# A change to a kernel

A Trainium2 kernel in raw Bass. Each change is traced through the code before it is run; then its result is given, and at the end why.

## The inputs

The reference program's inputs, by name, type and shape:

~~~text
x: float32 [16, 128, 256]
ctx_1024: float32 [16, 128, 256]
L0_xattn_wq: float32 [256, 256]
L0_xattn_wk: float32 [256, 256]
L0_xattn_wv: float32 [256, 256]
L0_xattn_wo: float32 [256, 256]
L0_ffn_w_gate: float32 [768, 256]
L0_ffn_w_up: float32 [768, 256]
L0_ffn_w_down: float32 [256, 768]
L1_xattn_Wq: float32 [256, 256]
L1_xattn_bq: float32 [256]
L1_xattn_Wk: float32 [256, 256]
L1_xattn_bk: float32 [256]
L1_xattn_Wv: float32 [256, 256]
L1_xattn_bv: float32 [256]
L1_xattn_Wo: float32 [256, 256]
L1_xattn_bo: float32 [256]
L1_ffn_norm_gamma: float32 [256]
L1_ffn_slot_norm_gamma: float32 [256]
L1_ffn_slot_embeds: float32 [8, 128, 256]
L1_ffn_w1: float32 [8, 256, 1024]
L1_ffn_b1: float32 [8, 1024]
L1_ffn_w2: float32 [8, 1024, 256]
L1_ffn_b2: float32 [8, 256]
L2_xattn_Wq: float32 [256, 256]
L2_xattn_bq: float32 [256]
L2_xattn_Wk: float32 [256, 256]
L2_xattn_bk: float32 [256]
L2_xattn_Wv: float32 [256, 256]
L2_xattn_bv: float32 [256]
L2_xattn_Wo: float32 [256, 256]
L2_xattn_bo: float32 [256]
L2_ffn_W_r: float32 [256, 256]
L2_ffn_W_k: float32 [256, 256]
L2_ffn_W_v: float32 [256, 256]
L2_ffn_mu_r: float32 [256]
L2_ffn_mu_k: float32 [256]
L3_xattn_Wq: float32 [256, 256]
L3_xattn_bq: float32 [256]
L3_xattn_Wk: float32 [256, 256]
L3_xattn_bk: float32 [256]
L3_xattn_Wv: float32 [256, 256]
L3_xattn_bv: float32 [256]
L3_xattn_Wo: float32 [256, 256]
L3_xattn_bo: float32 [256]
L3_ffn_W1: float32 [8, 256, 1024]
L3_ffn_b1: float32 [8, 1024]
L3_ffn_W2: float32 [8, 1024, 256]
L3_ffn_b2: float32 [8, 256]
L3_ffn_Wr: float32 [256, 8]
L3_ffn_br: float32 [8]
~~~

## The kernel

This version passes the check below. Parts that the changes do not touch are left out, as marked.

~~~python
from contextlib import ExitStack
import numpy as np
import concourse.bass as bass
from concourse import mybir
F32 = mybir.dt.float32
BF16 = mybir.dt.bfloat16
F16 = mybir.dt.float16
U32 = mybir.dt.uint32
I32 = mybir.dt.int32
I16 = mybir.dt.int16
ALU = mybir.AluOpType
ACT = mybir.ActivationFunctionType
AX = mybir.AxisListType
RMAX = bass.bass_isa.ReduceOp.max
B, L, D = 16, 128, 256
P = 128
C = D // P
H, DH = 16, 16
HC = H // C
LN_EPS = 1e-5
WINDOW = 64
PAIRS = B // 2 - 1
G4 = B // 4
E = 8
# ... lines 25 to 28 left out
def enough(eng, sem, value):
    if not isinstance(value, int) or value > 0:
        eng.wait_ge(sem, value)
class Links:
    def __init__(self, eng, sem, per, n):
        self.eng, self.sem, self.per, self.base, self.k = eng, sem, per, n * per, 0
# ... lines 35 to 38 left out
    def done(self):
        assert self.k == self.per, (self.k, self.per)
class Tiles:
    def __init__(self, nc, ctx, name):
        self.nc, self.ctx, self.name = nc, ctx, name
# ... lines 44 to 48 left out
    def sb(self, name, shape, dt=F32):
        return self.ctx.enter_context(self.nc.sbuf_tensor(f"{self.name}_{name}", shape, dt))
    def ps(self, name, shape, dt=F32):
        return self.ctx.enter_context(self.nc.psum_tensor(f"{self.name}_{name}", shape, dt))
    def sem(self, name):
        self.sems.append(self.nc.alloc_semaphore(name=f"{self.name}_{name}"))
        return self.sems[-1]
def walk(eng, step):
    step(0, 0, True, True)
    step(1, 1, True, True)
    with eng.Fori(1, PAIRS) as j:
        step(2 * j, 0, True, True)
        step(2 * j + 1, 1, True, True)
    step(B - 2, 0, True, False)
    step(B - 1, 1, False, False)
def batch_stats(dve, X, stats, n):
    return dve.bn_stats(stats[:, n, :], X[:, n, :])
RSQRT_MAGIC = float(0x5F3759DF)
NEWTON_STEPS = 3
def layernorm_begin(dve, t):
    link = Links(dve, t.ln_link, 4 + 3 * NEWTON_STEPS, 0)
    for n in range(B):
        last = dve.bn_aggr(t.meanvar[:, n, :], t.stats[:, n, :])
# ... lines 72 to 75 left out
    for _ in range(NEWTON_STEPS):
# ... lines 77 to 80 left out
def layernorm_apply(dve, t, n, parity):
    enough(dve, t.xn_used, n - 1)
    dve.tensor_scalar(t.xn[:, parity, :], t.X[:, n, :], t.meanvar[:, n, 0:1], t.rstd[:, n, :],
                      ALU.subtract, ALU.mult).then_inc(t.xn_ready, 1)
def layernorm_tiles(t, env):
    t.X, t.stats = env.X, env.stats
    t.meanvar = t.sb("meanvar", [P, B, 2])
    t.ln_var = t.sb("ln_var", [P, B, 1])
    t.ln_half = t.sb("ln_half", [P, B, 1], I32)
    t.ln_tmp = t.sb("ln_tmp", [P, B, 1])
    t.rstd = t.sb("rstd", [P, B, 1])
    t.xn = t.sb("xn", [P, 2, D])
    t.ln_link = t.sem("ln_link")
    t.xn_ready = t.sem("xn_ready")
def add_to_x(dve, t, n, change, change_made, added):
    link = Links(dve, t.add_link, 1, n)
    dve.wait_ge(change_made, n + 1)
    link(dve.tensor_tensor(t.X[:, n, :], t.X[:, n, :], change, ALU.add))
    link.done()
    batch_stats(dve, t.X, t.stats, n).then_inc(added, 1)
def load_context(sp, t, n, parity):
    enough(sp, t.ctx_used, n - 1)
    sp.dma_start(t.ctx_in[:, parity, :], t.ctx_dram[n]).then_inc(t.ctx_ready[parity], 16)
def context_tiles(t, ctx_dram):
    t.ctx_dram = ctx_dram
    t.ctx_in = t.sb("ctx_in", [P, 2, D])
    t.ctx_ready = [t.sem(f"ctx_ready{i}") for i in range(2)]
def context_count(n, parity):
    return 8 * (n - parity) + 16
TOKENS = 256
HALVES = TOKENS // P
NTILES = (2 * B * L + E * (TOKENS - 1)) // TOKENS
# ... lines 113 to 352 stand in the diff
RING = 6
JOBS = G4 * C
def ring_bank(first, r):
    return (first + r) % RING
def attention(nc, env, layer, windowed=False, rotary=False):
    K, W = env.consts, env.attention_inputs[layer]
    SCALE = float(DH) ** -0.5
    with ExitStack() as ctx:
        t = Tiles(nc, ctx, f"at{layer}")
        layernorm_tiles(t, env)
        NB = 2
        wT = t.sb("wT", [P, 4, C, D])
        ident = t.sb("ident", [P, P])
        ident_b = t.sb("ident_b", [P, P], BF16)
        slot_of_row = t.sb("slot_of_row", [P, HR])
        slot_sel = t.sb("slot_sel", [P, HR, P], BF16)
        parity_of_row = t.sb("parity_of_row", [P, 2])
        bias_cols = t.sb("bias_cols", [P, NB, C])
        bq_parity = t.sb("bq_parity", [P, 2, C])
        bo = t.sb("bo", [P, D])
        bv = t.sb("bv", [P, D])
        xn = t.sb("xn_ring", [P, 4, D])
        xT = t.sb("xT", [P, C, B, L])
        ctxT = t.sb("ctxT", [P, C, B, L])
# ... lines 377 to 386 left out
        ps = t.ps("ps", [P, 8, 512])
# ... lines 388 to 391 left out
        consts_in = t.sem("consts_in")
        w_in = [t.sem(f"w_in{i}") for i in range(4)]
        ctx_in = [t.sem(f"ctx_in{g}") for g in range(G4)]
# ... lines 395 to 398 left out
        v_made, v_ready = t.sem("v_made"), t.sem("v_ready")
# ... lines 400 to 406 left out
        out_made, out_added = t.sem("out_made"), t.sem("out_added")
# ... lines 408 to 419 left out
        CONSTS = 16 * (len(consts) + 3)
# ... lines 421 to 423 left out
        block = ctx.enter_context(nc.Block())
# ... lines 425 to 429 left out
        def _(sp):
            def load_weight(i):
                sp.dma_start(wT[:, i], W["w"][i].rearrange("(c p) n -> p c n", p=P)).then_inc(w_in[i], 16)
            def load_context(g):
                sp.dma_start(ctxT[:, :, 4 * g:4 * g + 4], env.ctxT[:, :, 4 * g:4 * g + 4]).then_inc(ctx_in[g], 16)
# ... lines 435 to 438 left out
            for tile, name in consts:
                sp.dma_start(tile[:], K[name]).then_inc(consts_in, 16)
            sp.dma_start(bo[:], W["bo"].unsqueeze(0).to_broadcast([P, D])).then_inc(consts_in, 16)
            sp.dma_start(bv[:], W["bv"].unsqueeze(0).to_broadcast([P, D])).then_inc(consts_in, 16)
# ... lines 443 to 447 left out
        def _(pe):
            def project(job, weight, source, o, g):
                cols = slice(o * P, (o + 1) * P)
                pe.wait_ge(w_in[weight], 16)
                for k in range(C):
                    last = pe.matmul(ps[:, job % 2 if rotary else job % 4], wT[:, weight, k, cols],
                                     source[:, k, 4 * g:4 * g + 4].rearrange("p b l -> p (b l)"),
                                     start=k == 0, stop=k == C - 1)
                last.then_inc(proj_made, 1)
            def project_keys(g, o):
                job = C * g + o
                pe.wait_ge(ctx_in[g], 16)
# ... lines 460 to 476 left out
            def project_values(n):
# ... lines 478 to 481 left out
                last.then_inc(v_made, 1)
            def turn_x(n):
                pe.wait_ge(t.xn_ready, n + 1)
# ... lines 485 to 488 left out
            def add_window(first, banks):
                half = P // 2
                for r in banks:
                    for part in range(2):
                        rows = slice(half * part, half * part + half)
# ... lines 494 to 498 left out
            def maxima(n):
                first = max_banks(n)
                if n == 0:
                    pe.wait_ge(proj_out, 2 * JOBS)
                    pe.wait_ge(v_ready, B)
# ... lines 504 to 507 left out
                for j in range(HR):
                    for r in range(R):
                        rows = slice(32 * r, 32 * r + 32)
# ... lines 511 to 517 left out
            def scores(n):
# ... lines 519 to 524 left out
                for c in range(C):
                    for r in range(R):
                        rows = slice(32 * r, 32 * r + 32)
# ... lines 528 to 530 left out
            def shift(n):
                first = shift_banks(n)
                pe.wait_ge(maxT_ready, n + 1)
                for j in range(HR):
                    for r in range(R):
                        rows = slice(32 * r, 32 * r + 32)
# ... lines 537 to 560 left out
            def output(n):
                pe.wait_ge(attT_ready, n + 1)
                pe.wait_ge(maxT_ready, min(n + 4, B))
                for c in range(C):
                    last = pe.matmul(ps_a[:, 1], attT[:, c], wT[:, WO, c], start=c == 0, stop=c == C - 1)
                last.then_inc(out_made, 1)
# ... lines 567 to 607 left out
        def _(act):
# ... lines 609 to 639 left out
            def exponentials(n, pair):
                act.wait_ge(shifted, n + 1)
                enough(act, pv_made, n - 1)
                at = ring_bank(shift_banks(n), 2 * pair)
# ... lines 644 to 686 left out
        def _(dve):
# ... lines 688 to 720 left out
            def values_out(n):
                dve.wait_ge(v_made, n + 1)
                dve.tensor_tensor(v1[:, n, :, :, 0:DH], ps[:, 4 + n % 2, 0:D].rearrange("p (j r d) -> p j r d", j=HR, r=R),
                                  bv[:].rearrange("p (j r d) -> p j r d", j=HR, r=R), ALU.add).then_inc(v_ready, 1)
            def maxima(n, pair):
                dve.wait_ge(max_made, n + 1)
                enough(dve, max_turned, n)
                at = ring_bank(max_banks(n), 2 * pair)
# ... lines 729 to 777 left out
        def _(pool):
            for half in range(2):
                pool.memset(v1[:, half * B // 2:(half + 1) * B // 2, :, :, DH:], 1.0).then_inc(ones_made, 1)
def windowed_attention(nc, env):
    attention(nc, env, 1, windowed=True)
# ... lines 783 to 785 left out
    attention(nc, env, 3, rotary=True)
# ... lines 787 to 791 left out
    t.xn_used = t.x_turned
def turn_x(pe, t, ident):
    def step(n, parity, one_ahead, two_ahead):
        pe.wait_ge(t.xn_ready, n + 1)
        enough(pe, t.xT_ready, n - 1)
        for c in range(C):
            last = pe.transpose(t.ps_x[:, parity, c * P:(c + 1) * P], t.xn[:, parity, c * P:(c + 1) * P], ident[:])
        last.then_inc(t.x_turned, 1)
    walk(pe, step)
def turned_x_out(act, t, high=None):
    def step(n, parity, one_ahead, two_ahead):
        act.wait_ge(t.x_turned, n + 1)
        if high is not None:
            act.activation(high[:, :, n, :], t.ps_x[:, parity, 0:D].rearrange("p (c l) -> p c l", c=C), ACT.Copy)
        act.activation(t.xT[:, :, n, :], t.ps_x[:, parity, 0:D].rearrange("p (c l) -> p c l", c=C),
                       ACT.Copy).then_inc(t.xT_ready, 1)
    walk(act, step)
def receptance_ffn(nc, env):
    A, K = env.inputs, env.consts
# ... lines 811 to 813 left out
        t.add_link = t.sem("add_link")
        w_raw = t.sb("w_raw", [P, 3, C, D])
        wT = t.sb("wT", [P, 3, C, D])
        ident = t.sb("ident", [P, P])
# ... lines 818 to 827 left out
        ps_r, ps_k, ps_v = (t.ps(f"ps_{n}", [P, D]) for n in "rkv")
        consts_in, weights_in = t.sem("consts_in"), t.sem("weights_in")
# ... lines 830 to 833 left out
        v_made, change_made, out_added = t.sem("v_made"), t.sem("change_made"), t.sem("out_added")
        t.xn_used = turned
        block = ctx.enter_context(nc.Block())
        @block.sync
        def _(sp):
            for i, name in enumerate(("W_r", "W_k", "W_v")):
                sp.dma_start(w_raw[:, i], A[f"L2_ffn_{name}"].rearrange("(c p) n -> p c n", p=P)).then_inc(weights_in, 16)
            sp.dma_start(ident[:], K["ident"]).then_inc(consts_in, 16)
            for i, name in enumerate(("mu_r", "mu_k")):
                sp.dma_start(mu[:, i], A[f"L2_ffn_{name}"].rearrange("(c p) -> p c", p=P),
                             allow_slow_non_contiguous=True).then_inc(consts_in, 16)
# ... lines 845 to 881 left out
            def step(n, parity, one_ahead, two_ahead):
                value(n, parity)
                if two_ahead:
                    turn(n + 2, parity)
                if one_ahead:
                    receptance_and_key(n + 1, 1 - parity)
# ... lines 888 to 911 left out
            def step(n, parity, one_ahead, two_ahead):
                if two_ahead:
                    x_out(n + 2, parity)
                if one_ahead:
                    key_and_gate_out(n + 1, 1 - parity)
# ... lines 917 to 944 left out
            def step(n, parity, one_ahead, two_ahead):
                key(n, parity)
                if two_ahead:
                    layernorm_apply(dve, t, n + 2, parity)
                if one_ahead:
                    mix(n + 1, 1 - parity)
                add_output(n, parity)
# ... lines 952 to 963 left out
def quantised_ffn(nc, env):
    A, K = env.inputs, env.consts
    QMAX, WQMAX, SIG_STEPS = 2.0 ** 15 - 1, 7.0, 65536.0
    PAIRS_EACH = 2 * FC
    with ExitStack() as ctx:
        t = Tiles(nc, ctx, "qf")
        layernorm_tiles(t, env)
        X = env.X
        ident = t.sb("ident", [P, P])
        xn = t.sb("xn_ring", [P, 4, D])
# ... lines 974 to 997 left out
        ps = t.ps("ps", [P, 6, 512])
        ps_out = t.ps("ps_out", [P, 2, 512])
# ... lines 1000 to 1002 left out
        consts_in, made_consts = t.sem("consts_in"), t.sem("made_consts")
# ... lines 1004 to 1014 left out
        out_made, x_added, out_added = t.sem("out_made"), t.sem("x_added"), t.sem("out_added")
        block = ctx.enter_context(nc.Block())
# ... lines 1017 to 1026 left out
        def _(sp):
            sp.dma_start(ident[:], K["ident"]).then_inc(consts_in, 16)
            for i in TURNED:
                w = A[f"L0_ffn_{('w_up', 'w_gate', 'w_down')[i]}"]
                sp.dma_start(raw[i].rearrange("p (c n) -> p c n", n=w.shape[1]),
                             w.rearrange("(c p) n -> p c n", p=P)).then_inc(weights_in[i], 16)
# ... lines 1033 to 1084 left out
            def output(n):
                pe.wait_ge(prodT_ready, n + 1)
                enough(pe, out_added, n - 1)
                for c in range(FC):
                    for a, (x, w) in enumerate(SPLIT):
                        last = pe.matmul(ps_out[:, n % 2, 0:D], prodT[:, n % 2, x, c * L:(c + 1) * L], w_outT[:, w, c],
                                         start=(c, a) == (0, 0), stop=(c, a) == (FC - 1, 2))
                last.then_inc(out_made, 1)
# ... lines 1093 to 1335 left out
    A, K = env.inputs, env.consts
    WB, XB = 3, 3
    HALF = PART // 2
# ... lines 1339 to 1341 left out
        xn = t.sb("xn_all", [P, B, D])
        xrow = t.sb("xrow", [P, B, 2, D], F16)
        xT = t.sb("xT", [P, 2, C, P])
        ident = t.sb("ident", [P, P])
        ident_h = t.sb("ident_h", [P, P], F16)
        iota = t.sb("iota", [P, P])
# ... lines 1348 to 1355 left out
        top = t.sb("top", [P, B, 8])
# ... lines 1357 to 1360 left out
        hit = t.sb("hit", [P, 2, B, E])
# ... lines 1362 to 1378 left out
        pair = t.sb("pair", [P, NQ])
# ... lines 1380 to 1403 left out
        consts_in, made_consts = t.sem("consts_in"), t.sem("made_consts")
# ... lines 1405 to 1420 left out
        block = ctx.enter_context(nc.Block())
        CONSTS = 16 * 7
# ... lines 1423 to 1729 left out
    for _ in range(NEWTON_STEPS):
# ... lines 1731 to 1737 left out
def slot_ffn(nc, env):
    A, K = env.inputs, env.consts
    ES = E * P
    NT = len(ROWS)
    with ExitStack() as ctx:
        t = Tiles(nc, ctx, "sl")
        X, stats = env.X, env.stats
        meanvar = t.sb("meanvar", [P, B, 2])
# ... lines 1746 to 1749 left out
        ident = t.sb("ident", [P, P])
# ... lines 1751 to 1763 left out
        xn = t.sb("xn", [P, B // 2, D])
# ... lines 1765 to 1795 left out
        ps_out = t.ps("ps_out", [P, 512])
        ps_rows = [b.bitcast(F16)[:, 0:2 * D] for b in (ps_h[:, 0], ps_h[:, 1], ps_out[:])]
        ps_rmax = ps_out[:].bitcast(BF16)[:, 0:P]
        slots_in, consts_in, b2_in, made_consts, cleared = (t.sem(n) for n in ("slots_in", "consts_in", "b2_in", "made_consts", "cleared"))
# ... lines 1800 to 1813 left out
        eo_made, result_ready, out_made, out_added = (t.sem(n) for n in ("eo_made", "result_ready", "out_made", "out_added"))
        end_link = t.sem("end_link")
        block = ctx.enter_context(nc.Block())
        CONSTS = 16 * 5
# ... lines 1818 to 1823 left out
        def _(sp):
# ... lines 1825 to 1839 left out
        def _(pe):
            def turn_row(m):
# ... lines 1842 to 1845 left out
                for a in range(2):
                    for c in range(C):
                        at = (a * C + c) * P
# ... lines 1849 to 1965 left out
        def _(act):
# ... lines 1967 to 1994 left out
            def weights(q):
                act.wait_ge(smax_ready, q + 1)
                enough(act, disp_turned, q - 1)
                for b in range(4):
                    act.activation(dispT[:, q % 2, b], ps_lt[:, b], ACT.Exp, bias=neg_smax[:, q % 2, b:b + 1],
                                   accum_out=disp_sum[:, q % 2, b]).then_inc(dispT_made, 1)
# ... lines 2001 to 2059 left out
        def _(pool):
            pool.memset(result_parts[:, :, 0], 1.0).then_inc(cleared, 1)
            pool.memset(result_parts[:, :, 1], 0.0).then_inc(cleared, 1)
            pool.memset(neg_rmax[:], 0.0).then_inc(cleared, 1)
            pool.wait_ge(squared, E)
            pool.memset(acc[:], 0.0).then_inc(cleared, 1)
        @block.vector
        def _(dve):
            def row(m):
                kind, i = ROWS[m]
                if kind == "x":
                    if i >= B // 2:
                        dve.wait_ge(row_split, i - B // 2 + 1)
                    dve.tensor_scalar(xn[:, i % (B // 2)], X[:, i], meanvar[:, i, 0:1], x_scale[:, i],
                                      ALU.subtract, ALU.mult).then_inc(row_ready, 1)
# ... lines 2075 to 2079 left out
            def low_part(m):
# ... lines 2081 to 2083 left out
                dve.tensor_tensor(parts[:, 1], whole, parts[:, 0], ALU.subtract).then_inc(row_split, 1)
            def weights_low(e, chunk):
                dve.wait_ge(w_high, CHUNKS * e + chunk + 1)
                dve.scalar_tensor_tensor(weight_chunk((w1[:, e % 2, 1], w2[:, e % 2, 1]), chunk), weight_chunk((w1_in, w2_in), chunk),
                                         w1_scale[:, chunk:chunk + 1] if chunk < C else W_SCALE,
                                         weight_chunk((w1[:, e % 2, 0], w2[:, e % 2, 0]), chunk),
                                         ALU.mult, ALU.subtract).then_inc(w_split, 1)
# ... lines 2091 to 2103 left out
            def dispatch_out(q):
# ... lines 2105 to 2109 left out
                dve.tensor_tensor(disp[:, q % 2, 1], ps_in[:, 0], disp[:, q % 2, 0], ALU.subtract).then_inc(disp_ready, 1)
            def inputs_rest(q):
                for c in range(C):
                    dve.wait_ge(in_ready, C * q + c + 1)
                    dve.tensor_tensor(slot_inT[:, q % 2, 1, c], ps_in[:, c], slot_inT[:, q % 2, 0, c], ALU.subtract).then_inc(in_split, 1)
            def combine_rest(q):
                dve.wait_ge(comb_high, q + 1)
                dve.tensor_tensor(comb_parts[:, q % 2, 1], combT[:], comb_parts[:, q % 2, 0], ALU.subtract).then_inc(comb_split, 1)
            def rest_of_hidden(q, j):
# ... lines 2119 to 2125 left out
                dve.tensor_tensor(hT[:, 1, j], h[:, j % 2], hT[:, 0, j], ALU.subtract).then_inc(h_split, 1)
            def add(q, b):
                at = 4 * (q % G4) + b
                dve.wait_ge(out_made, 4 * q + b + 1)
                dve.tensor_tensor(acc[:, at], acc[:, at], ps_out[:, 0:D + 1], ALU.add).then_inc(out_added, 1)
            def result_of(q, b):
# ... lines 2132 to 2134 left out
                dve.scalar_tensor_tensor(result[:, b % 2], ps_eo[:, b % 2, 0:D], 1.0 / W_SCALE, b2[:, q // G4],
                                         ALU.mult, ALU.add).then_inc(result_ready, 1)
# ... lines 2137 to 2139 left out
                dve.tensor_tensor(result_parts[:, b % 2, 1, 0:D], result[:, b % 2], result_parts[:, b % 2, 0, 0:D],
                                  ALU.subtract).then_inc(result_split, 1)
# ... lines 2142 to 2153 left out
            dve.wait_ge(consts_in, CONSTS)
            dve.tensor_copy(ident_h[:], ident[:]).then_inc(made_consts, 1)
            dve.tensor_copy(ident_b[:], ident[:]).then_inc(made_consts, 1)
            for m in range(4):
                low_part(m)
            dve.tensor_copy(row_sel[:], ident[:, 0:B].unsqueeze(2).to_broadcast([P, B, P])).then_inc(made_consts, 1)
# ... lines 2160 to 2219 left out
            def invert_sums(first, end):
                dve.wait_ge(out_added, B * (E - 1) + end)
# ... lines 2222 to 2229 left out
            invert_sums(0, 2 * 4)
            for j in range(HJ):
                rest_of_hidden(q, j)
                if j % 2 == 1:
                    finish(j - 1, j + 1)
            add(q - 1, 3)
            invert_sums(2 * 4, 3 * 4)
            for b in range(4):
                result_of(q, b)
                if b in (1, 2):
                    finish(2 * 4 + 2 * (b - 1), 2 * 4 + 2 * b)
            add(q, 3)
            invert_sums(3 * 4, B)
            finish(3 * 4, B)
            link.done()
PHASES = [autocorrelation, quantised_ffn, windowed_attention, slot_ffn, full_attention, receptance_ffn, rotary_attention, routed_ffn]
class Env:
    def __init__(self, inputs, turned, consts, scratch, out, X, stats):
        self.inputs, self.consts, self.out, self.X, self.stats = inputs, consts, out, X, stats
# ... lines 2249 to 2272 stand in the diff
    f8 = np.float64
    tok = np.arange(L, dtype=f8)[:, None]
    freq = np.arange(L // 2, dtype=f8)[None, :]
# ... lines 2276 to 2282 stand in the diff
    even[0] = 1.0 / L
    nyquist[0] = np.cos(np.pi * tok[:, 0]) / L
    idft = np.concatenate([np.concatenate([even, nyquist]), np.concatenate([-odd, odd])], axis=1)
    row = np.arange(P)
    inv_freq = 1.0 / np.float32(10000.0) ** (np.arange(0, DH, 2, dtype=np.float32) / DH)
    position_angle = np.arange(L, dtype=np.float32)[None, :] * inv_freq[row % (DH // 2)][:, None]
    window = np.where(np.abs(row[:, None] - row[None, :]) <= WINDOW, 0.0, HUGE_NEGATIVE)
    tables = {
        "slot_of_row": row[:, None] % 32 == np.arange(HR)[None, :],
        "parity_of_row": row[:, None] // DH % 2 == np.arange(2)[None, :],
        "window": np.concatenate([window[P // 2:, :P // 2], window[:P // 2, P // 2:]]),
        "cosT": np.cos(position_angle),
        "sinT": np.sin(position_angle) * np.where(row[:, None] % DH < DH // 2, -1, 1),
        "dft": dft,
        "idft": idft,
        "iota": np.broadcast_to(np.arange(DH), (P, DH)),
        "row_mod": (row % DH + P)[:, None],
        "head_mask": np.repeat((row[:, None] // DH == np.arange(HC)[None, :]), DH, axis=1),
        "ident": np.eye(P),
        "half_swap": row[:, None] == (row ^ DH // 2)[None, :],
# ... lines 2303 to 2309 left out
def kernel(**inputs):
# ... lines 2311 to 2319 left out
    ctxT = dram("ctxT", array["ctx_1024"].reshape(B, L, C, P).transpose(3, 2, 0, 1))
    by_slot = (np.arange(H).reshape(C, R, 2).transpose(0, 2, 1).reshape(H, 1) * DH + np.arange(DH)).reshape(D)
    attention_inputs = {}
    for layer in (1, 2, 3):
# ... lines 2324 to 2326 left out
        rows = [bias["q"], bias["k"]]
# ... lines 2328 to 2341 left out
~~~

## The check

Each version is built for the chip and then run in the instruction-level simulator with its race detector on. The run must end, and the outputs must be finite and agree with the reference within bounds. A version can fail by a data race, a semaphore race, a deadlock, NaN or inf, wrong values, a read of memory that it has not written, or a refusal by the build. The simulator fills memory that was never written with NaN and refuses most reads of bytes that still belong to an earlier tile.

## Change 1, to the kernel above

~~~diff
--- before.py
+++ after.py
@@ -113,240 +113,316 @@
 NQ = NTILES * HALVES
 TILE_SHIFT = 8
 PART = C * HID
+def layernorm_part(dve, t, nth, lo, hi):
+    link = Links(dve, t.ln_link, 4 + 3 * NEWTON_STEPS, nth)
+    at = slice(lo, hi)
+    for n in range(lo, hi):
+        last = dve.bn_aggr(t.meanvar[:, n, :], t.stats[:, n, :])
+    link(last)
+    link(dve.tensor_scalar(t.ln_var[:, at], t.meanvar[:, at, 1:2], LN_EPS, None, ALU.add))
+    link(dve.tensor_scalar(t.ln_half[:, at], t.ln_var[:, at].bitcast(I32), 1, None, ALU.logical_shift_right))
+    link(dve.tensor_scalar(t.rstd[:, at].bitcast(I32), t.ln_half[:, at], -1.0, RSQRT_MAGIC, ALU.mult, ALU.add))
+    for _ in range(NEWTON_STEPS):
+        link(dve.scalar_tensor_tensor(t.ln_tmp[:, at], t.rstd[:, at], -0.5, t.rstd[:, at], ALU.mult, ALU.mult))
+        link(dve.tensor_tensor(t.ln_tmp[:, at], t.ln_tmp[:, at], t.ln_var[:, at], ALU.mult))
+        link(dve.scalar_tensor_tensor(t.rstd[:, at], t.ln_tmp[:, at], 1.5, t.rstd[:, at], ALU.add, ALU.mult))
+    link.done()
 def autocorrelation(nc, env):
     A, K = env.inputs, env.consts
+    NPAIRS = B // 2
+    TOPS = 2 * C
+    HALF = P // 2
     with ExitStack() as ctx:
         t = Tiles(nc, ctx, "ac")
         layernorm_tiles(t, env)
-        t.add_link = t.sem("add_link")
-        context_tiles(t, A["ctx_1024"])
-        FX = 4 * P
+        X, stats = env.X, env.stats
         wq, wk, wv, wo = (t.sb(f"w{n}", [P, C, D]) for n in "qkvo")
-        dft = t.sb("dft", [P, 3 * P])
+        dft = t.sb("dft", [P, P])
         idft = t.sb("idft", [P, 2, L])
         head_mask = t.sb("head_mask", [P, HC, DH])
         iota = t.sb("iota", [P, DH])
         row_mod = t.sb("row_mod", [P, 1])
-        specT = t.sb("specT", [P, 2, C, FX])
-        qv = t.sb("qv", [P, 2, 2 * D])
-        prod = t.sb("prod", [P, 2, 2, D])
-        corr = t.sb("corr", [P, 2, C, L])
-        top = t.sb("top", [P, C, 8])
-        lag = t.sb("lag", [P, C, 8], U32)
-        src_f = t.sb("src_f", [P, C, 4])
-        src_i = t.sb("src_i", [P, C, 4], I32)
-        src = t.sb("src", [P, C, 4], I32)
-        below = t.sb("below", [P, C, 4])
-        ew = t.sb("ew", [P, C, 4])
-        ew_sum = t.sb("ew_sum", [P, C])
-        ew_inv = t.sb("ew_inv", [P, C])
-        hit = t.sb("hit", [P, C, DH, 4])
-        hit_w = t.sb("hit_w", [P, C, DH, 4])
-        mix = t.sb("mix", [P, C, DH])
-        mix_n = t.sb("mix_n", [P, C, DH])
-        mix_block = t.sb("mix_block", [P, 2, C, HC, DH])
-        mixT = t.sb("mixT", [P, 2, C, P])
-        rolled = t.sb("rolled", [P, 2, 2, DH, H // 2])
         ident = t.sb("ident", [P, P])
-        ps_spec = t.ps("ps_spec", [P, C, FX])
-        ps_qv = t.ps("ps_qv", [P, 2 * D])
+        ctx_all = t.sb("ctx_all", [P, B, D])
+        ctxT = t.sb("ctxT", [P, C, B * L])
+        xn = t.sb("xn_pair", [P, 2, 2, D])
+        specT = t.sb("specT", [P, 2, 2, C, 2, P])
+        q = t.sb("q", [P, 2, 2, D])
+        k_swapped = t.sb("k_swapped", [P, 2, 2, D])
+        v = t.sb("v", [P, 2, C, 2 * L])
+        prod = t.sb("prod", [P, 2, 2, 2, D])
+        corr = t.sb("corr", [P, 2, TOPS, L])
+        top = t.sb("top", [P, TOPS, 8])
+        lag = t.sb("lag", [P, TOPS, 8], U32)
+        src_f = t.sb("src_f", [P, TOPS, 4])
+        src_i = t.sb("src_i", [P, TOPS, 4], I32)
+        src = t.sb("src", [P, TOPS, 4], I32)
+        below = t.sb("below", [P, TOPS, 4])
+        ew = t.sb("ew", [P, TOPS, 4])
+        ew_sum = t.sb("ew_sum", [P, TOPS])
+        ew_inv = t.sb("ew_inv", [P, TOPS])
+        hit = t.sb("hit", [P, TOPS, DH, 4])
+        hit_w = t.sb("hit_w", [P, TOPS, DH, 4])
+        mix = t.sb("mix", [P, TOPS, DH])
+        mix_n = t.sb("mix_n", [P, TOPS, DH])
+        mix_block = t.sb("mix_block", [P, 2, TOPS, HC, DH])
+        mixT = t.sb("mixT", [P, 2, TOPS, P])
+        rolled = t.sb("rolled", [P, 2, 2, 2, DH, H // 2])
+        ps_spec = t.ps("ps_spec", [P, 2, C, 2, P])
+        ps_q = t.ps("ps_q", [P, 2, D])
         ps_k = t.ps("ps_k", [P, 2, D])
-        ps_corr = t.ps("ps_corr", [P, C, L])
-        ps_mixT = t.ps("ps_mixT", [P, C, P])
-        ps_rolled = t.ps("ps_rolled", [P, H // 2, 2, DH])
-        ps_out = t.ps("ps_out", [P, D])
-        consts_in = t.sem("consts_in")
+        ps_v = t.ps("ps_v", [P, C, 2 * L])
+        ps_corr = t.ps("ps_corr", [P, TOPS, L])
+        ps_mix = t.ps("ps_mix", [P, TOPS, P])
+        ps_out = t.ps("ps_out", [P, 2, D])
+        x_in = [t.sem(f"x_in{i}") for i in range(2)]
+        ctx_in = [t.sem(f"ctx_in{g}") for g in range(G4)]
+        ctxT_in = [t.sem(f"ctxT_in{g}") for g in range(G4)]
+        dft_in, qk_in, wv_in, idft_in, mix_in, wo_in = (t.sem(n) for n in ("dft_in", "qk_in", "wv_in", "idft_in", "mix_in", "wo_in"))
         spec_made, spec_ready = t.sem("spec_made"), t.sem("spec_ready")
-        t.xn_used = t.ctx_used = spec_made
-        qkv_made = t.sem("qkv_made")
-        qv_ready = t.sem("qv_ready")
-        prod_ready = t.sem("prod_ready")
+        qk_made, q_ready, swap_ready, prod_ready = (t.sem(n) for n in ("qk_made", "q_ready", "swap_ready", "prod_ready"))
+        v_made, v_ready = t.sem("v_made"), t.sem("v_ready")
         corr_made, corr_ready = t.sem("corr_made"), t.sem("corr_ready")
         top_link = t.sem("top_link")
-        below_ready = t.sem("below_ready")
-        ew_ready = t.sem("ew_ready")
-        mix_ready = t.sem("mix_ready")
+        below_ready, ew_ready, mix_ready = t.sem("below_ready"), t.sem("ew_ready"), t.sem("mix_ready")
         mixT_made, mixT_ready = t.sem("mixT_made"), t.sem("mixT_ready")
         rolled_made, rolled_ready = t.sem("rolled_made"), t.sem("rolled_ready")
-        out_made, out_added = t.sem("out_made"), t.sem("out_added")
+        out_made, x_added = t.sem("out_made"), t.sem("x_added")
         TOP_LINKS = 9
+        MIX_CONSTS = 4 * 16
         block = ctx.enter_context(nc.Block())
         @block.sync
         def _(sp):
-            for w, name in ((wq, "wq"), (wk, "wk"), (wv, "wv"), (wo, "wo")):
-                sp.dma_start(w[:], A[f"L0_xattn_{name}"].rearrange("(c p) n -> p c n", p=P)).then_inc(consts_in, 16)
-            for tile, name in ((dft, "dft"), (iota, "iota"), (row_mod, "row_mod"), (ident, "ident")):
-                sp.dma_start(tile[:], K[name]).then_inc(consts_in, 16)
-            sp.dma_start(idft[:], K["idft"].rearrange("p (a n) -> p a n", a=2)).then_inc(consts_in, 16)
-            sp.dma_start(head_mask[:], K["head_mask"].rearrange("p (a n) -> p a n", a=HC)).then_inc(consts_in, 16)
-            load_context(sp, t, 0, 0)
-            load_context(sp, t, 1, 1)
-            def step(n, parity, one_ahead, two_ahead):
-                if two_ahead:
-                    load_context(sp, t, n + 2, parity)
-            walk(sp, step)
-        CONSTS = 10 * 16
+            def load_ctx(g):
+                sp.dma_start(ctx_all[:, 4 * g:4 * g + 4], A["ctx_1024"][4 * g:4 * g + 4].rearrange("b l d -> l b d")).then_inc(ctx_in[g], 16)
+            def load_ctxT(g):
+                sp.dma_start(ctxT[:, :, g * 512:(g + 1) * 512].rearrange("p c (b l) -> p c b l", l=L),
+                             env.ctxT[:, :, 4 * g:4 * g + 4]).then_inc(ctxT_in[g], 16)
+            def load_weight(w, name, sem):
+                sp.dma_start(w[:], A[f"L0_xattn_{name}"].rearrange("(c p) n -> p c n", p=P)).then_inc(sem, 16)
+            rows = A["x"].rearrange("b l d -> l b d")
+            sp.dma_start(X[:, 0:4], rows[:, 0:4]).then_inc(x_in[0], 16)
+            sp.dma_start(dft[:], K["dft"]).then_inc(dft_in, 16)
+            load_ctx(0)
+            load_weight(wq, "wq", qk_in)
+            load_weight(wk, "wk", qk_in)
+            sp.dma_start(X[:, 4:B], rows[:, 4:B]).then_inc(x_in[1], 16)
+            load_ctxT(0)
+            load_weight(wv, "wv", wv_in)
+            sp.dma_start(idft[:], K["idft"].rearrange("p (a n) -> p a n", a=2)).then_inc(idft_in, 16)
+            for tile, name in ((iota, "iota"), (row_mod, "row_mod"), (ident, "ident")):
+                sp.dma_start(tile[:], K[name]).then_inc(mix_in, 16)
+            sp.dma_start(head_mask[:], K["head_mask"].rearrange("p (a n) -> p a n", a=HC)).then_inc(mix_in, 16)
+            load_weight(wo, "wo", wo_in)
+            for g in range(1, G4):
+                load_ctx(g)
+                load_ctxT(g)
         @block.tensor
         def _(pe):
-            def spectra(n, parity):
-                pe.wait_ge(t.xn_ready, n + 1)
-                pe.wait_ge(t.ctx_ready[parity], context_count(n, parity))
-                enough(pe, spec_ready, n)
-                for c in range(C):
-                    cs = slice(c * P, (c + 1) * P)
-                    pe.matmul(ps_spec[:, c, 0:P], t.xn[:, parity, cs], dft[:, 0:P], start=True, stop=True)
-                    last = pe.matmul(ps_spec[:, c, P:FX], t.ctx_in[:, parity, cs], dft[:], start=True, stop=True)
+            def spectra(j):
+                pe.wait_ge(t.xn_ready, 2 * j + 2)
+                pe.wait_ge(ctx_in[j // 2], 16)
+                enough(pe, spec_ready, j)
+                for b in range(2):
+                    for c in range(C):
+                        cs = slice(c * P, (c + 1) * P)
+                        pe.matmul(ps_spec[:, b, c, 0], xn[:, j % 2, b, cs], dft[:], start=True, stop=True)
+                        last = pe.matmul(ps_spec[:, b, c, 1], ctx_all[:, 2 * j + b, cs], dft[:], start=True, stop=True)
                 last.then_inc(spec_made, 1)
-            def project(n, parity):
-                pe.wait_ge(spec_ready, n + 1)
-                enough(pe, prod_ready, n)
-                for c in range(C):
-                    pe.matmul(ps_qv[:, 0:D], specT[:, parity, c, 0:P], wq[:, c, :], start=c == 0, stop=c == C - 1)
+            def queries_keys(j):
+                pe.wait_ge(spec_ready, j + 1)
+                enough(pe, prod_ready, 2 * j)
+                for b in range(2):
+                    for c in range(C):
+                        pe.matmul(ps_q[:, b], specT[:, j % 2, b, c, 0], wq[:, c], start=c == 0, stop=c == C - 1)
+                for b in range(2):
+                    for c in range(C):
+                        last = pe.matmul(ps_k[:, b], specT[:, j % 2, b, c, 1], wk[:, c], start=c == 0, stop=c == C - 1)
+                last.then_inc(qk_made, 1)
+            def values(j):
+                pe.wait_ge(ctxT_in[j // 2], 16)
+                enough(pe, v_ready, j)
                 for m in range(C):
                     for c in range(C):
-                        pe.matmul(ps_qv[:, D + m * P:D + (m + 1) * P], wv[:, c, m * P:(m + 1) * P],
-                                  specT[:, parity, c, 2 * P:3 * P], start=c == 0, stop=c == C - 1)
-                for a, at in ((0, P), (1, 3 * P)):
+                        last = pe.matmul(ps_v[:, m], wv[:, c, m * P:(m + 1) * P], ctxT[:, c, j * 2 * L:(j + 1) * 2 * L],
+                                         start=c == 0, stop=c == C - 1)
+                last.then_inc(v_made, 1)
+            def correlate(j):
+                pe.wait_ge(prod_ready, 2 * j + 2)
+                enough(pe, corr_ready, j)
+                for b in range(2):
                     for c in range(C):
-                        last = pe.matmul(ps_k[:, a, :], specT[:, parity, c, at:at + P], wk[:, c, :],
-                                         start=c == 0, stop=c == C - 1)
-                last.then_inc(qkv_made, 1)
-            def correlate(n, parity):
-                pe.wait_ge(prod_ready, n + 1)
-                enough(pe, corr_ready, n)
-                for c in range(C):
+                        for a in range(2):
+                            last = pe.matmul(ps_corr[:, b * C + c], prod[:, j % 2, a, b, c * P:(c + 1) * P], idft[:, a],
+                                             start=a == 0, stop=a == 1)
+                last.then_inc(corr_made, 1)
+            def turn_mix(j):
+                pe.wait_ge(mix_ready, j + 1)
+                enough(pe, rolled_ready, 2 * j)
+                for i in range(TOPS):
+                    last = pe.transpose(ps_mix[:, i], mix_block[:, j % 2, i].rearrange("p h d -> p (h d)"), ident[:])
+                last.then_inc(mixT_made, 1)
+            def roll_values(j):
+                pe.wait_ge(mixT_ready, j + 1)
+                pe.wait_ge(v_ready, j + 1)
+                for b in range(2):
+                    for c in range(C):
+                        last = pe.matmul(ps_mix[:, b * C + c], v[:, j % 2, c, b * L:(b + 1) * L], mixT[:, j % 2, b * C + c],
+                                         start=True, stop=True)
+                last.then_inc(rolled_made, 1)
+            def output(j):
+                pe.wait_ge(rolled_ready, 2 * j + 2)
+                enough(pe, x_added, j)
+                for b in range(2):
                     for a in range(2):
-                        last = pe.matmul(ps_corr[:, c, :], prod[:, parity, a, c * P:(c + 1) * P], idft[:, a, :],
+                        last = pe.matmul(ps_out[:, b], rolled[:, j % 2, b, a].rearrange("p d k -> p (d k)"), wo[:, a],
                                          start=a == 0, stop=a == 1)
-                last.then_inc(corr_made, 1)
-            def turn_mix(n, parity):
-                pe.wait_ge(mix_ready, n + 1)
-                enough(pe, mixT_ready, n)
-                for c in range(C):
-                    last = pe.transpose(ps_mixT[:, c, :], mix_block[:, parity, c].rearrange("p h d -> p (h d)"),
-                                        ident[:])
-                last.then_inc(mixT_made, 1)
-            def roll_values(n, parity):
-                pe.wait_ge(mixT_ready, n + 1)
-                enough(pe, rolled_ready, n)
-                for c in range(C):
-                    last = pe.matmul(ps_rolled[:, c * HC // 2:(c + 1) * HC // 2].rearrange("p k a d -> p (k a d)"),
-                                     qv[:, parity, D + c * P:D + (c + 1) * P], mixT[:, parity, c, :],
-                                     start=True, stop=True)
-                last.then_inc(rolled_made, 1)
-            def output(n, parity):
-                pe.wait_ge(rolled_ready, n + 1)
-                enough(pe, out_added, n)
-                for a in range(2):
-                    last = pe.matmul(ps_out[:], rolled[:, parity, a].rearrange("p d k -> p (d k)"), wo[:, a, :],
-                                     start=a == 0, stop=a == 1)
                 last.then_inc(out_made, 1)
-            pe.wait_ge(consts_in, CONSTS)
-            spectra(0, 0)
-            project(0, 0)
-            spectra(1, 1)
-            correlate(0, 0)
-            def step(n, parity, one_ahead, two_ahead):
-                if one_ahead:
-                    project(n + 1, 1 - parity)
-                turn_mix(n, parity)
-                if two_ahead:
-                    spectra(n + 2, parity)
-                roll_values(n, parity)
-                if one_ahead:
-                    correlate(n + 1, 1 - parity)
-                output(n, parity)
-            walk(pe, step)
+            pe.wait_ge(dft_in, 16)
+            spectra(0)
+            pe.wait_ge(qk_in, 32)
+            queries_keys(0)
+            spectra(1)
+            pe.wait_ge(wv_in, 16)
+            values(0)
+            pe.wait_ge(idft_in, 16)
+            correlate(0)
+            pe.wait_ge(mix_in, MIX_CONSTS)
+            pe.wait_ge(wo_in, 16)
+            for j in range(NPAIRS):
+                if j >= 1:
+                    output(j - 1)
+                if j + 1 < NPAIRS:
+                    queries_keys(j + 1)
+                if j + 2 < NPAIRS:
+                    spectra(j + 2)
+                turn_mix(j)
+                if j + 1 < NPAIRS:
+                    values(j + 1)
+                roll_values(j)
+                if j + 1 < NPAIRS:
+                    correlate(j + 1)
+            output(NPAIRS - 1)
         @block.scalar
         def _(act):
-            def spectra_out(n, parity):
-                act.wait_ge(spec_made, n + 1)
-                enough(act, qkv_made, n - 1)
-                act.activation(specT[:, parity], ps_spec[:], ACT.Copy).then_inc(spec_ready, 1)
-            def qv_out(n, parity):
-                act.wait_ge(qkv_made, n + 1)
-                enough(act, rolled_made, n - 1)
-                act.activation(qv[:, parity], ps_qv[:], ACT.Copy).then_inc(qv_ready, 1)
-            def correlation_out(n, parity):
-                act.wait_ge(corr_made, n + 1)
-                enough(act, mix_ready, n - 1)
-                act.activation(corr[:, parity], ps_corr[:], ACT.Copy).then_inc(corr_ready, 1)
-            def weights(n, parity):
-                act.wait_ge(below_ready, n + 1)
-                enough(act, mix_ready, n)
+            def spectra_out(j):
+                act.wait_ge(spec_made, j + 1)
+                enough(act, qk_made, j - 1)
+                act.activation(specT[:, j % 2], ps_spec[:], ACT.Copy).then_inc(spec_ready, 1)
+            def queries_keys_out(j):
+                act.wait_ge(qk_made, j + 1)
+                enough(act, prod_ready, 2 * (j - 1))
+                act.activation(q[:, j % 2], ps_q[:], ACT.Copy).then_inc(q_ready, 1)
+                act.activation(k_swapped[0:HALF, j % 2], ps_k[HALF:P], ACT.Copy).then_inc(swap_ready, 1)
+                act.activation(k_swapped[HALF:P, j % 2], ps_k[0:HALF], ACT.Copy).then_inc(swap_ready, 1)
+            def values_out(j):
+                act.wait_ge(v_made, j + 1)
+                enough(act, rolled_made, j - 1)
+                act.activation(v[:, j % 2], ps_v[:], ACT.Copy).then_inc(v_ready, 1)
+            def correlation_out(j):
+                act.wait_ge(corr_made, j + 1)
+                enough(act, mix_ready, j - 1)
+                act.activation(corr[:, j % 2], ps_corr[:], ACT.Copy).then_inc(corr_ready, 1)
+            def weights(j):
+                act.wait_ge(below_ready, j + 1)
+                enough(act, mix_ready, j)
                 act.activation(ew[:], below[:], ACT.Exp).then_inc(ew_ready, 1)
-            def mixT_out(n, parity):
-                act.wait_ge(mixT_made, n + 1)
-                enough(act, rolled_made, n - 1)
-                act.activation(mixT[:, parity], ps_mixT[:], ACT.Copy).then_inc(mixT_ready, 1)
-            def rolled_out(n, parity):
-                act.wait_ge(rolled_made, n + 1)
-                enough(act, out_made, n - 1)
-                act.activation(rolled[:, parity], ps_rolled[:].rearrange("p k a d -> p a d k"),
-                               ACT.Copy).then_inc(rolled_ready, 1)
-            spectra_out(0, 0)
-            qv_out(0, 0)
-            spectra_out(1, 1)
-            correlation_out(0, 0)
-            def step(n, parity, one_ahead, two_ahead):
-                weights(n, parity)
-                if one_ahead:
-                    qv_out(n + 1, 1 - parity)
-                mixT_out(n, parity)
-                if two_ahead:
-                    spectra_out(n + 2, parity)
-                rolled_out(n, parity)
-                if one_ahead:
-                    correlation_out(n + 1, 1 - parity)
-            walk(act, step)
+            def mixT_out(j):
+                act.wait_ge(mixT_made, j + 1)
+                enough(act, rolled_made, j - 1)
+                act.activation(mixT[:, j % 2], ps_mix[:], ACT.Copy).then_inc(mixT_ready, 1)
+            def rolled_out(j):
+                act.wait_ge(rolled_made, j + 1)
+                enough(act, out_made, j - 1)
+                for b in range(2):
+                    act.activation(rolled[:, j % 2, b], ps_mix[:, b * C:(b + 1) * C].rearrange("p c (k a d) -> p a d (c k)", a=2, d=DH),
+                                   ACT.Copy).then_inc(rolled_ready, 1)
+            spectra_out(0)
+            queries_keys_out(0)
+            spectra_out(1)
+            values_out(0)
+            correlation_out(0)
+            for j in range(NPAIRS):
+                weights(j)
+                if j + 1 < NPAIRS:
+                    queries_keys_out(j + 1)
+                if j + 2 < NPAIRS:
+                    spectra_out(j + 2)
+                mixT_out(j)
+                if j + 1 < NPAIRS:
+                    values_out(j + 1)
+                rolled_out(j)
+                if j + 1 < NPAIRS:
+                    correlation_out(j + 1)
         @block.vector
         def _(dve):
-            def products(n, parity):
-                dve.wait_ge(qv_ready, n + 1)
-                enough(dve, corr_made, n - 1)
-                dve.tensor_tensor(prod[:, parity], qv[:, parity, 0:D].unsqueeze(1).to_broadcast([P, 2, D]), ps_k[:],
-                                  ALU.mult).then_inc(prod_ready, 1)
-            def make_mix(n, parity):
-                link = Links(dve, top_link, TOP_LINKS, n)
-                dve.max(top[:, 0, :], corr[:, parity, 0, :])
-                link(dve.max(top[:, 1, :], corr[:, parity, 1, :]))
-                dve.tensor_tensor(below[:], top[:, :, 0:4], top[:, :, 0:1].to_broadcast([P, C, 4]),
+            def normal_pair(j):
+                enough(dve, spec_made, j - 1)
+                for n in (2 * j, 2 * j + 1):
+                    dve.tensor_scalar(xn[:, j % 2, n % 2], X[:, n], t.meanvar[:, n, 0:1], t.rstd[:, n],
+                                      ALU.subtract, ALU.mult).then_inc(t.xn_ready, 1)
+            def products(j):
+                dve.wait_ge(q_ready, j + 1)
+                dve.wait_ge(swap_ready, 2 * j + 2)
+                enough(dve, corr_made, j - 1)
+                dve.tensor_tensor(prod[:, j % 2, 0], q[:, j % 2], ps_k[:], ALU.mult).then_inc(prod_ready, 1)
+                dve.tensor_tensor(prod[:, j % 2, 1], q[:, j % 2], k_swapped[:, j % 2], ALU.mult).then_inc(prod_ready, 1)
+            def make_mix(j):
+                link = Links(dve, top_link, TOP_LINKS, j)
+                corr_j = corr[:, j % 2]
+                dve.wait_ge(corr_ready, j + 1)
+                for i in range(TOPS):
+                    last = dve.max(top[:, i, :], corr_j[:, i, :])
+                link(last)
+                dve.tensor_tensor(below[:], top[:, :, 0:4], top[:, :, 0:1].to_broadcast([P, TOPS, 4]),
                                   ALU.subtract).then_inc(below_ready, 1)
-                dve.max_index(lag[:, 0, :], top[:, 0, :], corr[:, parity, 0, :])
-                link(dve.max_index(lag[:, 1, :], top[:, 1, :], corr[:, parity, 1, :]))
+                for i in range(TOPS):
+                    last = dve.max_index(lag[:, i, :], top[:, i, :], corr_j[:, i, :])
+                link(last)
                 link(dve.tensor_scalar(src_f[:], lag[:, :, 0:4], -1.0, row_mod[:, 0:1], ALU.mult, ALU.add))
                 link(dve.tensor_copy(src_i[:], src_f[:]))
                 link(dve.tensor_scalar(src[:], src_i[:], DH - 1, None, ALU.bitwise_and))
-                link(dve.tensor_tensor(hit[:], iota[:].unsqueeze(1).unsqueeze(3).to_broadcast([P, C, DH, 4]),
-                                       src[:].unsqueeze(2).to_broadcast([P, C, DH, 4]), ALU.is_equal))
-                dve.wait_ge(ew_ready, n + 1)
-                dve.tensor_tensor(hit_w[:], hit[:], ew[:].unsqueeze(2).to_broadcast([P, C, DH, 4]), ALU.mult)
+                link(dve.tensor_tensor(hit[:], iota[:].unsqueeze(1).unsqueeze(3).to_broadcast([P, TOPS, DH, 4]),
+                                       src[:].unsqueeze(2).to_broadcast([P, TOPS, DH, 4]), ALU.is_equal))
+                dve.wait_ge(ew_ready, j + 1)
+                dve.tensor_tensor(hit_w[:], hit[:], ew[:].unsqueeze(2).to_broadcast([P, TOPS, DH, 4]), ALU.mult)
                 link(dve.tensor_reduce(ew_sum[:], ew[:], AX.X, ALU.add))
                 dve.tensor_reduce(mix[:], hit_w[:], AX.X, ALU.add)
                 link(dve.reciprocal(ew_inv[:], ew_sum[:]))
-                link(dve.tensor_tensor(mix_n[:], mix[:], ew_inv[:].unsqueeze(2).to_broadcast([P, C, DH]), ALU.mult))
-                enough(dve, mixT_made, n - 1)
-                for c in range(C):
-                    last = dve.tensor_tensor(mix_block[:, parity, c], head_mask[:],
-                                             mix_n[:, c, :].unsqueeze(1).to_broadcast([P, HC, DH]), ALU.mult)
-                last.then_inc(mix_ready, 1)
+                link(dve.tensor_tensor(mix_n[:], mix[:], ew_inv[:].unsqueeze(2).to_broadcast([P, TOPS, DH]), ALU.mult))
+                enough(dve, mixT_made, j - 1)
+                dve.tensor_tensor(mix_block[:, j % 2], head_mask[:].unsqueeze(1).to_broadcast([P, TOPS, HC, DH]),
+                                  mix_n[:].unsqueeze(2).to_broadcast([P, TOPS, HC, DH]), ALU.mult).then_inc(mix_ready, 1)
                 link.done()
-            layernorm_begin(dve, t)
-            for n in range(2):
-                layernorm_apply(dve, t, n, n)
-            dve.wait_ge(consts_in, CONSTS)
-            products(0, 0)
-            def step(n, parity, one_ahead, two_ahead):
-                dve.wait_ge(corr_ready, n + 1)
-                if two_ahead:
-                    layernorm_apply(dve, t, n + 2, parity)
-                make_mix(n, parity)
-                if one_ahead:
-                    products(n + 1, 1 - parity)
-                if not (isinstance(n, int) and n == 0):
-                    add_to_x(dve, t, n - 1, ps_out[:], out_made, out_added)
-            walk(dve, step)
-            add_to_x(dve, t, B - 1, ps_out[:], out_made, out_added)
+            def add_pair(j):
+                pair = slice(2 * j, 2 * j + 2)
+                dve.wait_ge(out_made, j + 1)
+                dve.tensor_tensor(X[:, pair], X[:, pair], ps_out[:], ALU.add).then_inc(x_added, 1)
+                dve.wait_ge(x_added, j + 1)
+                for n in (2 * j, 2 * j + 1):
+                    batch_stats(dve, X, stats, n)
+            dve.wait_ge(x_in[0], 16)
+            for n in range(4):
+                batch_stats(dve, X, stats, n)
+            layernorm_part(dve, t, 0, 0, 4)
+            for j in range(2):
+                normal_pair(j)
+            dve.wait_ge(x_in[1], 16)
+            for n in range(4, B):
+                batch_stats(dve, X, stats, n)
+            layernorm_part(dve, t, 1, 4, B)
+            products(0)
+            normal_pair(2)
+            dve.wait_ge(mix_in, MIX_CONSTS)
+            for j in range(NPAIRS):
+                make_mix(j)
+                if j + 1 < NPAIRS:
+                    products(j + 1)
+                if j >= 1:
+                    add_pair(j - 1)
+                if j + 3 < NPAIRS:
+                    normal_pair(j + 3)
+            add_pair(NPAIRS - 1)
 HUGE_NEGATIVE = -1e30
 R = 4
 HR = H // R
@@ -2249,24 +2325,11 @@
         self.b1_cols = consts["b1_cols"]
         self.ctxT, self.attention_inputs = turned
         self.x_rows, self.pair_rows = scratch
-def load_x(nc, env):
-    with ExitStack() as ctx:
-        x_in = ctx.enter_context(nc.semaphore("x_in"))
-        block = ctx.enter_context(nc.Block())
-        @block.sync
-        def _(sp):
-            sp.dma_start(env.X[:], env.inputs["x"].rearrange("b l d -> l b d")).then_inc(x_in, 16)
-        @block.vector
-        def _(dve):
-            dve.wait_ge(x_in, 16)
-            for n in range(B):
-                batch_stats(dve, env.X, env.stats, n)
 def build_program(nc, inputs, turned, consts, scratch, out):
     with ExitStack() as ctx:
         X = ctx.enter_context(nc.sbuf_tensor("X", [P, B, D], F32))
         stats = ctx.enter_context(nc.sbuf_tensor("stats", [P, B, 6], F32))
         env = Env(inputs, turned, consts, scratch, out, X, stats)
-        load_x(nc, env)
         for phase in PHASES:
             phase(nc, env)
 def constants():
@@ -2276,7 +2339,7 @@
     angle = 2 * np.pi * tok * freq / L
     cos, sin = np.cos(angle), np.sin(angle)
     sin[:, 0] = np.cos(np.pi * tok[:, 0])
-    dft = np.concatenate([cos, sin, np.eye(L), sin, cos], axis=1)
+    dft = np.concatenate([cos, sin], axis=1)
     even = 2.0 / L * np.cos(angle).T
     odd = 2.0 / L * np.sin(angle).T
     nyquist = even.copy()
~~~

### Trace

1. The diff in order.
 - `layernorm_part(dve, t, nth, lo, hi)` is new. It touches `stats`, `meanvar`, `ln_var`, `ln_half`, `rstd`, `ln_tmp` over a range of n, and `ln_link`.
 - The `autocorrelation` tiles change from one batch row per trip to pairs. `ctx_all`, `ctxT`, `k_swapped`, `v` and new PSUM tensors appear; `dft` shrinks to [P, P].
 - Loads are split over `x_in`, `ctx_in`, `ctxT_in`, `dft_in`, `qk_in`, `wv_in`, `idft_in`, `mix_in`, `wo_in`.
 - PE, ACT and DVE bodies become Python loops over 8 pairs.
 - `load_x` goes, and its X load and `bn_stats` calls move into the phase.
 - The `dft` table loses its eye, sin and cos parts.

2. PSUM space. `ps_spec` is 2·2·2·128 fp32 = 4096 bytes, two banks. `ps_q`, `ps_k`, `ps_v`, `ps_corr`, `ps_mix`, `ps_out` are 512 fp32 each, one bank each. The sum is 8 banks, exactly the limit. SBUF is near 130 KiB per partition with X, far below about 208 KiB.

3. Do the spectra still mean the same? The old table gave the context cos|sin, the plain transpose, and sin|cos. The third part only exchanges the 64-row halves of the key spectrum. `k_swapped[0:HALF, j % 2]` from `ps_k[HALF:P]` and its partner make that exchange, both [64, 2, 256], starting at partitions 0 and 64. The eye part was the transposed context, now `env.ctxT`, built as (P, C, B, L) from `ctx_1024`. Pair j reads columns 256j to 256j+255 of `ctxT`, in group j // 2 of 512. The values agree.

4. Loads. `qk_in` has two DMAs and is awaited at 32. `mix_in` has iota, row_mod, ident and head_mask: 64, equal to `MIX_CONSTS`. The others carry one DMA each, awaited at 16. Every wait is for the full total, so no partial count passes early. PE waits for `mix_in` before `ident`; DVE waits before `make_mix` reads `row_mod`, `iota`, `head_mask`.

5. PSUM sharing.
 - `ps_spec`: PE j waits `spec_ready` ≥ j, the copy of j-1.
 - `ps_q` and `ps_k`: ACT reads `ps_q`, then `ps_k` twice; DVE reads `ps_k` after `swap_ready` ≥ 2j+2, so both ACT reads are over. PE j waits `prod_ready` ≥ 2j; at j = 1 that is both products of pair 0.
 - `ps_mix` holds the turned mix, then the rolled values. `roll_values(j)` waits `mixT_ready` ≥ j+1; `turn_mix(j)` waits `rolled_ready` ≥ 2j, two increments per pair.
 - `ps_v`, `ps_corr`, `ps_out` wait on `v_ready`, `corr_ready`, `x_added` ≥ j.
 Groups in one bank finish before the next `start` is issued, so clearing the bits harms none.

6. SBUF slots of two. `specT` waits `qk_made` ≥ j-1, `q` waits `prod_ready` ≥ 2(j-1), `v` and `mixT` wait `rolled_made` ≥ j-1, `rolled` waits `out_made` ≥ j-1, `prod` waits `corr_made` ≥ j-1, `mix_block` waits `mixT_made` ≥ j-1. At j = 2 each asks for pair 0's reader. `normal_pair(2)` waits `spec_made` ≥ 1. All close.

7. Does a cycle arise? Trip 0: PE `queries_keys(1)` needs `spec_ready` 2 and `prod_ready` 2; `spectra(2)` needs `xn_ready` 6, supplied before the DVE loop. Trip 1: PE `output(0)` needs `rolled_ready` 2; `spectra(3)` needs `xn_ready` 8 from the end of DVE trip 0. Trip 2: `output(1)` needs `x_added` 1, from `add_pair(0)` in DVE trip 1. Trip 7: `output(6)` needs `x_added` 6, from DVE trip 6; the final `output(7)` needs 7, from trip 7. No cycle.

8. Operand shapes. `mix_block` multiplies [P, 4, 8, 16] patterns, three free dims, as `hit` has. `rolled_out` merges (c k): c step 128 equals 4 k-steps of 32, so three free dims remain. `ps_spec[:]` and `specT[:, j % 2]` have four free dims, 2·2·2·128, contiguous on both sides, so this fits.

9. `make_mix` links. Calls: max, max_index, src_f, src_i, src, hit, ew_sum, ew_inv, mix_n: nine, equal to `TOP_LINKS`. `mix` from `hit_w` follows the link on `ew_sum`, which is later than `hit_w` on the same queue. `add_pair` waits `x_added` ≥ j+1 before `bn_stats` reads X. Closed.

10. `layernorm_part` links: 1 + 3 + 9 = 13 = `4 + 3 * NEWTON_STEPS`; the second call starts at base 13. Counts close.

11. What orders the statistics before they are aggregated? The vector stream is `dve.wait_ge(x_in[0], 16)`, then `batch_stats(dve, X, stats, n)` for n = 0..3, then in `layernorm_part` `dve.bn_aggr(t.meanvar[:, n, :], t.stats[:, n, :])` for n = 0..3. `batch_stats` returns the instruction, but neither an increment nor a wait is attached here. The first `link` comes after the last `bn_aggr`. So `bn_stats(3)` writes `stats[:, 3]` and `bn_aggr(3)` reads it with only three other aggregations between and no semaphore. For n = 0 the gap is `bn_stats` 1 to 3.

12. Did the removed code supply an order? `load_x` ran the same `bn_stats` in its own `nc.Block()`, and `layernorm_begin` ran in the next block, so the block's end stood between them. That boundary left with `load_x`. The wait on `x_in` orders only the DMA before `bn_stats`.

13. Does one queue suffice? The Trainium skill's Vector engine page says the DRAIN does not make a same-engine read-after-write safe and that such a dependency is treated as needing a semaphore. It also reports that one intervening op removed the staleness in measurements, so the chip might return right bytes here. That is a timing observation, not an ordering edge, and a detector judges the edge. The surrounding code puts a link on every comparable dependency, including the new `x_added` wait.

14. The second batch repeats it: `bn_stats` for 4..15, then `bn_aggr` for 4..15, with no wait between. The wait on `x_in[1]` precedes those `bn_stats`. Here eleven instructions separate each pair, still with no edge.

15. Forecast. Banks, slots, counts and progress close. The unordered write and read of `stats` inside the vector stream is present on every schedule and is met at the start of the first phase. The remaining doubt is whether the detector accepts program order across intervening instructions. A data race is forecast.

Verdict before the run: it fails with a data race (chance of passing: 27 in 100).

### Result

The version failed with a data race.

~~~text
RaceCondition: Single-core race (core 0)
READ(stats) without proper synchronization with prior op WRITE(stats) which is DVE instruction #1, but this READ is only synchronized with DVE instructions through #0.
Prior Instruction I-698 : DVE BNStats wait:S[ac_x_in0]>=16 out=[dt.float32@stats_set:[[96, 128], [1, 6]]] in=[dt.float32@X_set:[[4096, 128], [1, 256]]] 
Current Instruction I-702 : DVE BNStatsAggregate out=[dt.float32@ac_meanvar_set:[[32, 128], [1, 2]]] in=[dt.float32@stats_set:[[96, 128], [1, 6]]] 
~~~

## Trying a fix

Steps 11 and 14 found this. DVE instruction #1, I-698, is the first `bn_stats` after `ac_x_in0`; I-702 is the first `bn_aggr`, synchronized only through #0. Each batch needs a completion increment on its last `bn_stats` and a wait before `layernorm_part`.

~~~diff
--- before.py
+++ after.py
@@ -189,4 +189,5 @@
         rolled_made, rolled_ready = t.sem("rolled_made"), t.sem("rolled_ready")
         out_made, x_added = t.sem("out_made"), t.sem("x_added")
+        stats_made = t.sem("stats_made")
         TOP_LINKS = 9
         MIX_CONSTS = 4 * 16
@@ -404,5 +405,7 @@
             dve.wait_ge(x_in[0], 16)
             for n in range(4):
-                batch_stats(dve, X, stats, n)
+                last = batch_stats(dve, X, stats, n)
+            last.then_inc(stats_made, 1)
+            dve.wait_ge(stats_made, 1)
             layernorm_part(dve, t, 0, 0, 4)
             for j in range(2):
@@ -410,5 +413,7 @@
             dve.wait_ge(x_in[1], 16)
             for n in range(4, B):
-                batch_stats(dve, X, stats, n)
+                last = batch_stats(dve, X, stats, n)
+            last.then_inc(stats_made, 1)
+            dve.wait_ge(stats_made, 2)
             layernorm_part(dve, t, 1, 4, B)
             products(0)
~~~

The last `bn_stats` of each batch raises `stats_made`, and the waits at 1 and 2 stand before the first `bn_aggr` of that batch, so every read of `stats` is ordered. One increment covers the batch, as with `link(last)` in `layernorm_part`. Both increments precede their waits on the same queue, so no deadlock arises. The new semaphore costs little room; the main remaining risk is a second fault later in the rewritten pair loop, which the early stop hid. Chance of passing: 86 in 100.

The patched version passed the check.

The run confirms that the check accepts one increment per batch, on the last `bn_stats`, with the waits at 1 and 2; no second fault showed. It tested both pairs together, so neither is proven alone, and the patched version was not run on a chip. The patch cures the fault and keeps the whole change. No other printed place needs the same mend.

## Why change 1 failed

The rule comes from the message: a read must be synchronized with the prior write even on one engine, and the instructions between do not count as order. In the passing kernel `load_x` ran the same `bn_stats` in its own `nc.Block()`, whose end likely ordered them before `layernorm_begin`. By the measurement that step 13 quotes, harm on a chip is unclear, since by the printed loops three instructions stand between each write and its read in the first batch, and eleven in the second.

The trace in hindsight. The forecast was right. Steps 11 and 12 decided it. Step 2 is false in "SBUF is near 130 KiB per partition with X": the printed tiles add up to about 112 KiB, still below 208. The result settles the doubt of step 15, whether program order with intervening instructions is accepted: it is not. Step 14's second batch has the same missing order, and the patched version supplies it with the wait of `stats_made` for 2. Step 12 takes the ordering of a block end as given, and no printed line shows it.

To carry over. When a block is merged away and its vector instructions move directly before their reader on the same engine, look for a completion increment and a wait that replace the block's end, however many instructions stand between.
